# A change to a kernel

A Trainium2 kernel in raw Bass. Each change is traced through the code before it is run; then its result is given, and at the end why.

## The inputs

From the reference program:

~~~python
kernel_name = 'mk_hybrid_d1_jaxref_r8_9868c2'
~~~

The reference program's inputs, by name, type and shape:

~~~text
L0_attn_a_x: float32 [2, 1024, 128]
L0_attn_a_W_query: float32 [128, 128]
L0_attn_a_W_key: float32 [128, 128]
L0_attn_a_W_value: float32 [128, 128]
L0_attn_a_W_proj: float32 [128, 128]
L0_attn_a_b_proj: float32 [128]
L0_attn_b_in_proj_w: float32 [384, 128]
L0_attn_b_in_proj_b: float32 [384]
L0_attn_b_out_w: float32 [128, 128]
L0_attn_b_out_b: float32 [128]
L0_ffn_Wr: float32 [8, 128]
L0_ffn_br: float32 [8]
L0_ffn_Wl1: float32 [8, 128, 512]
L0_ffn_bl1: float32 [8, 512]
L0_ffn_Wl2: float32 [8, 256, 128]
L0_ffn_bl2: float32 [8, 128]
L0_ffn_biases_N: float32 [8]
~~~

## The kernel

This version passes the check below. Parts that the changes do not touch are left out, as marked.

~~~python
from contextlib import ExitStack
import concourse.bass as bass
from concourse import mybir
F32 = mybir.dt.float32
BF16 = mybir.dt.bfloat16
F32R = mybir.dt.float32r
ALU = mybir.AluOpType
ACT = mybir.ActivationFunctionType
AX = mybir.AxisListType
P = 128
BATCH, TOKENS, DIM = 2, 1024, 128
ROLL = 32
TILES = TOKENS // P
QUADS = BATCH * 2
QT = 4
QCOLS = QT * P
EPS = 1e-5
A_HEADS, A_DIM = 16, 8
GROUP = 4
GROUPS = A_HEADS // GROUP
UNITS = BATCH * GROUPS
PARTS = 3
PAIR_ROWS = PARTS * PARTS * A_DIM
MAX_ROWS_FROM = PAIR_ROWS + PARTS
SCORE_ROWS = MAX_ROWS_FROM + PARTS
VCOLS = A_DIM + 1
A_SCALE = float(A_DIM) ** -0.5
EXPERTS, HID = 8, 256
B_HEADS, B_DIM, WIN = 8, 16, 64
B_PAIRS = B_HEADS // 2
WINS_PER_QUAD = QCOLS // WIN
B_SCALE = float(B_DIM) ** -0.5
NEG_BIG = -1e30
NEG_HUGE = -3e38
STEPS = []
for _c in range(2):
    for _j in range(4 * _c + 4):
        _q = max(P * _j, QCOLS * _c)
        STEPS.append((_c, _j, _q, QCOLS * (_c + 1) - _q))
N_STEPS = len(STEPS)
DIAG = [s for s, (c, j, q, w) in enumerate(STEPS) if q == P * j]
LAST_STEP = [3, N_STEPS - 1]
ROUNDS = []
for _i in range(TILES):
    for _h in range(GROUP):
        for _kc in range(1 + (_i >= QT)):
            ROUNDS.append((_i, _h, _kc, min(QCOLS, P * (_i + 1) - QCOLS * _kc)))
N_ROUNDS = len(ROUNDS)
HALF_ROUNDS = QT * GROUP
RING = 3
PV_AFTER = 3
AHEAD = 3
def stage_plan():
    plan = [("S1", r) for r in range(AHEAD)]
    work = sum(w for _, _, _, w in ROUNDS) / sum(GROUP * w for _, _, _, w in STEPS)
    r, done1, done2 = AHEAD, sum(ROUNDS[r][3] for r in range(AHEAD)), 0
    maxed = False
    def rounds_until(goal):
        nonlocal r, done1
        while r < N_ROUNDS and done1 < goal:
            plan.append(("S1", r))
            done1 += ROUNDS[r][3]
            r += 1
    for s in range(N_STEPS):
        for h in range(GROUP):
            plan.append(("S2", GROUP * s + h))
            done2 += STEPS[s][3]
            if (s, h) == (0, 1):
                plan.append(("CTX_PREV", 1))
            if (s, h) == (1, 0):
                plan.append(("MAX", 1))
            if h == PV_AFTER and s >= 1:
                plan.append(("PV", s - 1))
                if s - 1 == LAST_STEP[0]:
                    plan.append(("CTX_COPY", 0))
                if s - 1 == LAST_STEP[0] + 1:
                    plan.append(("CTX", 0))
            rounds_until(done2 * work)
        if not maxed and r >= HALF_ROUNDS + RING and s >= 7:
            plan.append(("MAX_NEXT", 0))
            maxed = True
    rounds_until(1 << 30)
    plan += [("PV", N_STEPS - 1), ("CTX_COPY", 1)]
    return plan
PLAN = stage_plan()
EARLY = {4: "NORM", 12: "TURN", 16: "ROUTER", 24: "ROUTER_EXP", 38: "WEIGHTS"}
ITEMS = [(n, f) for n in range(EXPERTS) for f in range(2)]
TURN_AT = 4
X_LOW_AT = 5
ROUTE_AT = 6
ROUTE_EXP_AT = 8
WEIGHTS_AT = 14
DOWN_LAG = 3
FINISH_AT = (1, 3, 5, 7)
Y_TURN_AT = DOWN_LAG + 1
Y_ADD_AT = Y_TURN_AT + 1
K_ACT, K_DVE, K_POOL = range(0, 4), range(4, 6), range(6, 8)
FIRST_QK_AT, FIRST_K_AT, FIRST_V_AT = 8, 9, 14
def b_plan():
    plan = [("STEPS", 2 * QUADS + 1)]
    pairs = QUADS * QT
    for t in range(pairs + 5):
        c, j = t // QT + 1, t % QT
        if t < pairs:
            plan.append(("S", t))
        for kind, lag in (("T", 2), ("O", 4), ("W", 3), ("Y", 5)):
            if 0 <= t - lag < pairs:
                plan.append((kind, t - lag))
        if t < pairs:
            plan.append(("E", t))
        if t >= 5 and (t - 5) % QT == QT - 1:
            plan.append(("ADD", (t - 5) // QT))
        if c < QUADS:
            plan += [[], [("NORM", 2 * QUADS + c)], [("QK", c), ("K_MASK", 2 * c)],
                     [("K_MASK", 2 * c + 1), ("V", c)]][j]
            if j == QT - 1 and c + 1 < QUADS:
                plan.append(("STEPS", 2 * QUADS + c + 1))
        plan += {9: [("STEPS", 3 * QUADS)], 12: [("NORM", 3 * QUADS), ("ROUTER", 0)],
                 15: [("ROUTER_EXP", 0)], 19: [("WEIGHTS", 0)]}.get(t, [])
    return plan
B_PLAN = b_plan()
class Chain:
    def __init__(self, eng, sem):
        self.eng, self.sem, self.n = eng, sem, 0
    def add(self, ins):
        self.n += 1
        return ins.then_inc(self.sem, 1)
    def settle(self):
        if self.n:
            self.eng.wait_ge(self.sem, self.n)
def build(nc, x, w_q, w_k, w_v, w_proj, b_proj, b_in_wt, b_in_b, b_in_b_t, b_out_wt, b_out_b,
          wr_t, br, wl1, bl1_t, wl2, bl2, biases, ident, ident_bf, causal, key_rows,
          expert_rows, head_mask, order, out):
    with ExitStack() as ctx:
        def sb(name, shape, dt=F32):
            return ctx.enter_context(nc.sbuf_tensor(name, shape, dt))
        def sem(name):
            return ctx.enter_context(nc.semaphore(name))
        q_dram = nc.dram_tensor("q_parts", [BATCH, 2, A_HEADS, 2 * PARTS - 1, A_DIM, QCOLS], BF16).ap()
        k_dram = nc.dram_tensor("k_parts", [BATCH, A_HEADS, PARTS, A_DIM, TOKENS], BF16).ap()
        xs = sb("x_rolled", [P, BATCH * TILES, DIM])
        xn = sb("x_normed", [P, QT, DIM])
        xn_t = sb("x_normed_t", [P, BATCH, TOKENS + ROLL])
        ident_s = sb("ident_s", [P, P])
        ident_b = sb("ident_b", [P, P], BF16)
        causal_s = sb("causal_s", [P, P], BF16)
        wa = sb("attn_a_weights", [P, 4, DIM])
        bproj_s = sb("bproj_s", [P, DIM])
        stats = sb("stats", [P, QT, 6])
        mv = sb("mean_var", [P, QT, 2])
        var_eps = sb("var_eps", [P, QT])
        minus_half = sb("minus_half", [P, QT])
        rstd = sb("rstd", [P, QT])
        v_s = sb("v_ones", [P, BATCH * TILES, A_HEADS, VCOLS])
        neg_max = sb("neg_max", [P, 2, GROUP, TILES])
        max_joined = sb("max_joined", [P, GROUP, QT])
        max_rest = sb("max_rest", [P, GROUP, QT])
        max_parts = sb("max_parts", [P, PARTS, GROUP, QT], BF16)
        max_t = sb("max_t", [PARTS * GROUP * QT, P], BF16)
        ctx_s = sb("ctx_s", [P, QCOLS])
        ctx_rec = sb("ctx_rec", [P, QT, GROUP])
# ... lines 162 to 171 left out
        with ExitStack() as early:
            region = early.enter_context(nc.sbuf_tensor("stacked_q_k", [P, BATCH, A_HEADS * TOKENS], F32))
            probs = early.enter_context(nc.sbuf_tensor("probs", [P, 2, GROUP, QCOLS], F32))
            scratch = early.enter_context(nc.sbuf_tensor("scratch", [P, 8, QCOLS], F32))
# ... lines 176 to 184 left out
        before = nc.sbuf_bytes_remaining
# ... lines 186 to 222 left out
        ps = ctx.enter_context(nc.psum_tensor("ps", [P, 8, QCOLS], F32))
        MISC = 7
# ... lines 225 to 311 left out
        def rolled(dram, b):
            full = TILES - 1
            yield (xs[:, b * TILES:b * TILES + full, :],
                   dram[b, ROLL:ROLL + full * P, :].rearrange("(t p) d -> p t d", p=P))
            yield xs[0:P - ROLL, b * TILES + full, :], dram[b, ROLL + full * P:TOKENS, :]
            yield xs[P - ROLL:P, b * TILES + full, :], dram[b, 0:ROLL, :]
        def quad_cols(c):
            return c // 2, ROLL + (c % 2) * QCOLS
        def b_banks(c):
            return (MISC, 6) if c == 0 else (0, 1)
        def norm_bank(g):
            return 0 if g in (QUADS, 3 * QUADS) else MISC
        def norm_steps(dve, chain, g):
            c = g % QUADS
            if g < QUADS:
                dve.wait_ge(s_x, 96)
            chain.settle()
            for t in range(QT):
                chain.add(nc.vector.bn_stats(stats[:, t, :], xs[:, c * QT + t, :]))
                yield
            chain.settle()
            for t in range(QT):
                chain.add(nc.vector.bn_aggr(mv[:, t, :], stats[:, t, :]))
                yield
            chain.settle()
            if g:
                dve.wait_ge(s_std, g)
            nc.vector.tensor_scalar_add(var_eps[:], mv[:, :, 1], EPS).then_inc(s_var, 1)
            yield
            dve.wait_ge(s_std, g + 1)
            if g:
                dve.wait_ge(s_norm_t, g)
            for t in range(QT):
                nc.vector.tensor_scalar(xn[:, t, :], xs[:, c * QT + t, :], mv[:, t, 0:1], rstd[:, t:t + 1],
                                        ALU.subtract, ALU.mult).then_inc(s_normed, 1)
                yield
        def norm_dve(dve, chain, g):
            for _ in norm_steps(dve, chain, g):
                pass
        def norm_pool(pool, g):
            pool.wait_ge(s_var, g + 1)
            if g:
                pool.wait_ge(s_normed, QT * g)
            nc.gpsimd.tensor_tensor(rstd[:], var_eps[:], minus_half[:], ALU.pow).then_inc(s_std, 1)
        def norm_pe(pe, g, bank=MISC):
            pe.wait_ge(s_normed, QT * (g + 1))
            for t in range(QT):
                ins = nc.tensor.transpose(ps[:, bank, t * P:(t + 1) * P], xn[:, t, :], ident_s[:])
            ins.then_inc(s_norm_t, 1)
        def norm_copy(act, g, r=None, bank=MISC):
            b, col = quad_cols(g % QUADS)
            act.wait_ge(s_norm_t, g + 1)
            if r is not None:
                if r >= 2:
                    act.wait_ge(s_up, 2 * len(ITEMS) * (r - 1))
                nc.scalar.copy(xh[:, r % 2, :], ps[:, bank, :]).then_inc(s_xh, 1)
            nc.scalar.copy(xn_t[:, b, col:col + QCOLS], ps[:, bank, :]).then_inc(s_xt, 1)
            if g < QUADS and g % 2:
                nc.scalar.copy(xn_t[:, b, 0:ROLL], ps[:, MISC, QCOLS - ROLL:QCOLS]).then_inc(s_xt, 1)
        PARTS_OUT = 2 * 16 * (3 * PARTS - 1)
        def xt_count(g):
            return g + 1 + (2 if g >= 3 else 1 if g >= 1 else 0)
        block = ctx.enter_context(nc.Block())
        def load_late(sp):
# ... lines 376 to 390 left out
        def load_w2(sp):
            sp.wait_ge(s_wlo, 4)
            for f in range(2):
                sp.dma_start(scratch[:, 0:4, :].rearrange("p a (n f d) -> p (a n) f d", n=2, f=2)[:, :, f, :],
                             wl2[:, f * P:(f + 1) * P, :].rearrange("n h d -> h n d")).then_inc(s_w2, 16)
        W_PIECES = EXPERTS + EXPERTS // 2
        def w_piece(m):
            if m < EXPERTS:
                return scratch[:, m, :], w1_hi[:, m, :], w1_lo[:, m, :]
            e = slice(2 * (m - EXPERTS), 2 * (m - EXPERTS) + 2)
            raw = scratch[:, m - EXPERTS, :].rearrange("p (n f d) -> p n f d", n=2, f=2)
            return raw, w2_hi[:, e], w2_lo[:, e]
        def w_piece_at(u, sh):
            s, h = divmod(sh, GROUP)
            plain = [t for t in range(N_STEPS) if t not in DIAG]
            if u > GROUPS and h == GROUP - 1 and s in plain:
                m = (u - GROUPS - 1) * len(plain) + plain.index(s)
                return m if m < W_PIECES else None
            return None
        @block.sync
# ... lines 411 to 424 left out
            def store_parts(b):
                for half in range(2):
                    cols = slice(half * QCOLS, (half + 1) * QCOLS)
                    sp.wait_ge(s_part3, 4 * b + 2 * half + 1)
                    for n in range(2 * PARTS - 1):
                        sp.dma_start(q_dram[b, half, :, n], part_s[:, 0, half, n % PARTS, :]).then_inc(s_parts_out, 16)
                    sp.wait_ge(s_part3, 4 * b + 2 * half + 2)
                    for n in range(PARTS):
                        sp.dma_start(k_dram[b, :, n, :, cols], part_s[:, 1, half, n, :]).then_inc(s_parts_out, 16)
            def load_rows(b):
                sp.wait_ge(s_parts_out, PARTS_OUT * (b + 1))
                for n, hs in enumerate((slice(0, GROUP), slice(GROUP, A_HEADS))):
                    for i in range(PARTS):
                        rows = slice(i * PARTS * A_DIM, (i + 1) * PARTS * A_DIM)
                        sp.dma_start(k_rows[b][rows, hs, :], k_dram[b].rearrange("h n d t -> (n d) h t")[:, hs, :])\
                            .then_inc(s_rows[b][n], 16)
                        for half in range(2):
                            sp.dma_start(q_rows[b][rows, half, hs, :],
                                         q_dram[b, half].rearrange("h n d t -> (n d) h t")
                                         [i * A_DIM:(i + PARTS) * A_DIM, hs, :]).then_inc(s_rows[b][n], 16)
# ... lines 445 to 464 left out
        W_ALL = 16 * 13
        @block.gpsimd
        def _(pool):
            chain = Chain(pool, s_pool)
            chain.add(nc.gpsimd.memset(minus_half[:], -0.5))
            chain.settle()
            norm_pool(pool, 0)
            norm_pool(pool, 1)
            nc.gpsimd.memset(v_s[:, :, :, A_DIM:VCOLS], 1.0).then_inc(s_ones, 1)
            for n in range(2 * QUADS):
                if n == QUADS:
                    norm_pool(pool, 2)
                    norm_pool(pool, 3)
                pool.wait_ge(s_part2, n + 1)
                p = part_s[:, n % 2, n // 2 % 2]
                nc.gpsimd.tensor_tensor(p[:, 2, :], rest_s[:, n % 2, :], p[:, 1, :], ALU.subtract).then_inc(s_part3, 1)
            def max_parts_of(u, half):
                n = 2 * u + half
                if half:
                    pool.wait_ge(s_joined, u + 1)
                else:
                    pool.wait_ge(s_s1_read, N_ROUNDS * u + HALF_ROUNDS)
                if n:
                    pool.wait_ge(s_maxt, n)
                m = neg_max[:, 0, :, QT * half:QT * half + QT]
                if half:
# ... lines 491 to 497 left out
                nc.gpsimd.tensor_tensor(max_parts[:, 2], max_rest[:], max_parts[:, 1], ALU.subtract).then_inc(s_maxp, 1)
                pool.wait_ge(s_maxp, n + 1)
            def mask_of(u, s):
                d = len(DIAG) * u + DIAG.index(s)
                pool.wait_ge(s_probs, GROUP * (N_STEPS * u + s + 1))
                tile = probs[:, s % 2, :, 0:P]
                nc.gpsimd.affine_select(out=tile, in_=tile, compare_op=ALU.is_ge, fill=0.0, base=0,
                                        pattern=[[0, GROUP], [1, P]], channel_multiplier=-1).then_inc(s_masked, 1)
            max_parts_of(0, 0)
            for u in range(UNITS):
                max_parts_of(u, 1)
                for kind, n in PLAN:
                    if kind == "S2" and n % GROUP == GROUP - 1 and n // GROUP in DIAG:
                        mask_of(u, n // GROUP)
                    if kind == "S2" and u == UNITS - 1 and EARLY.get(n) == "NORM":
                        norm_pool(pool, QUADS)
                    if kind == "S2" and w_piece_at(u, n) is not None:
                        m = w_piece_at(u, n)
                        raw, hi, lo = w_piece(m)
                        pool.wait_ge(s_whi, m + 1)
                        nc.gpsimd.tensor_tensor(lo, raw, hi.bitcast(F32), ALU.subtract).then_inc(s_wlo, 1)
                    if kind == "MAX_NEXT" and u + 1 < UNITS:
                        max_parts_of(u + 1, 0)
            def b_k_mask(c, heads):
                pool.wait_ge(s_bk1, c + 1)
                if c >= 2:
                    pool.wait_ge(s_bs, QT * (c - 1))
                for h in heads:
                    nc.gpsimd.tensor_scalar(bk_s[:, c % 2, h, :], bk1_s, mask_s[:, h:h + 1], None, ALU.mult)\
                        .then_inc(s_bkp, 1)
            def expert_items(f_index, items):
                for i in items:
                    if f_index == QUADS - 1 and i - FIRST_K_AT - 2 in (0, 2):
                        b_k_mask(0, [K_POOL[(i - FIRST_K_AT - 2) // 2]])
                    k = len(ITEMS) * f_index + i
                    pool.wait_ge(s_gate, k + 1)
                    pool.wait_ge(s_wide_c, k // 2 + 1)
                    if k >= 2:
                        pool.wait_ge(s_lo, k - 1)
                    nc.gpsimd.tensor_tensor(hidden[:, k % 2, :], gated[:, k % 2, :], ew_wide[:, (k // 2) % 2, :],
                                            ALU.mult).then_inc(s_hid, 1)
            pool.wait_ge(s_w, W_ALL)
            pool.wait_ge(s_wlo, W_PIECES)
            pool.wait_ge(s_pv, N_STEPS * UNITS)
            chain.add(nc.gpsimd.memset(b_vbd, 0.0))
            chain.add(nc.gpsimd.tensor_scalar(mask_bias, mask_s, b_bin[:, 1:2], None, ALU.mult))
            chain.add(nc.gpsimd.tensor_scalar(b_bout, b_bout, 2.0, None, ALU.mult))
            chain.settle()
            nc.gpsimd.memset(b_mx, 0.0).then_inc(s_late, 1)
            def moe(g0, r0):
                for c in range(QUADS):
                    expert_items(r0 + c, (0, 1))
                    if c + 1 < QUADS or g0 == QUADS:
                        norm_pool(pool, g0 + c + 1)
                    expert_items(r0 + c, range(2, len(ITEMS)))
            moe(QUADS, 0)
            for kind, n in B_PLAN:
                if kind == "STEPS":
                    norm_pool(pool, n)
                if kind == "K_MASK" and n % 2 == 0:
                    b_k_mask(n // 2, K_POOL)
            moe(3 * QUADS, QUADS)
        @block.scalar
        def _(act):
            def parts_act(n):
                act.wait_ge(s_qk_psum, n + 1)
                if n >= 4:
                    act.wait_ge(s_parts_out, PARTS_OUT)
                p = part_s[:, n % 2, n // 2 % 2]
                nc.scalar.copy(p[:, 0, :], ps[:, n % 2, :]).then_inc(s_part1, 1)
            def parts_act2(n):
                act.wait_ge(s_rest, n + 1)
                nc.scalar.copy(part_s[:, n % 2, n // 2 % 2, 1, :], rest_s[:, n % 2, :]).then_inc(s_part2, 1)
            def v_act(c):
                act.wait_ge(s_v_psum, c + 1)
                nc.scalar.copy(v_s[:, c * QT:(c + 1) * QT, :, 0:A_DIM],
                               ps[:, 2 + c % 2, :].rearrange("p (t h d) -> p t h d", t=QT, h=A_HEADS)).then_inc(s_v, 1)
            for b in range(BATCH):
                for g in (2 * b, 2 * b + 1):
                    norm_copy(act, g)
                for k in range(2):
                    parts_act(4 * b + 2 * k)
                    parts_act(4 * b + 2 * k + 1)
                    parts_act2(4 * b + 2 * k)
                    parts_act2(4 * b + 2 * k + 1)
                    v_act(2 * b + k)
            def max_copy(u, half):
                n = 2 * u + half
                act.wait_ge(s_maxt, n + 1)
                if n:
                    act.wait_ge(s_maxd, 16 * n)
                nc.scalar.copy(max_t[:], max_bank(ps)).then_inc(s_maxc, 1)
            def exps(u, sh):
                s, h = divmod(sh, GROUP)
                c, j, q, w = STEPS[s]
                k = N_STEPS * u + s
                if k >= 2 and h == 0:
                    act.wait_ge(s_pv, k - 1)
                n = GROUP * k + h
                act.wait_ge(s_s2, n + 1)
                nc.scalar.activation(probs[:, s % 2, h, 0:w], ps[:, RING + n % RING, 0:w], ACT.Exp,
                                     scale=A_SCALE).then_inc(s_probs, 1)
            def ctx_copy(u, half):
                n = 2 * u + half
                act.wait_ge(s_pv, N_STEPS * u + LAST_STEP[half] + 1)
                if n:
                    act.wait_ge(s_ctx_t, n)
                nc.scalar.copy(ctx_s[:], ps[:, 6, :]).then_inc(s_ctx_copied, 1)
            def ctx_finish(b, halves=(0, 1)):
                for k in halves:
                    act.wait_ge(s_ctxf_t, 2 * b + k + 1)
                    if b and k == 0:
                        act.wait_ge(s_proj, 2)
                    bank = k if b == 0 else 6
                    nc.scalar.copy(ctx_t[:, k * QCOLS:(k + 1) * QCOLS], ps[:, bank, :]).then_inc(s_ctxf, 1)
                    if k == 0:
                        nc.scalar.copy(ctx_t[:, TOKENS:TOKENS + ROLL], ps[:, bank, 0:ROLL]).then_inc(s_ctxf, 1)
            def router_exp(g, r):
                act.wait_ge(s_rshift, r + 1)
                nc.scalar.activation(r_s[5], r_s[4], ACT.Exp).then_inc(s_rexp, 1)
            def ew_copy(r, banks=(MISC, MISC - 1)):
                act.wait_ge(s_ew_t, r + 1)
                nc.scalar.copy(ew_rows[0:PARTS * EXPERTS, r % 2, :], ew_bank(ps, banks[0])).then_inc(s_ew_c, 1)
                nc.scalar.copy(ew_t[0:EXPERTS, r % 2, :], ps[0:EXPERTS, banks[1], :]).then_inc(s_ew_c, 1)
            max_copy(0, 0)
            for u in range(UNITS):
                for kind, n in PLAN:
                    if kind == "S2":
                        exps(u, n)
                        m = w_piece_at(u, n)
                        if m is not None:
                            if m < EXPERTS:
                                act.wait_ge(s_w1, 16)
                            else:
                                act.wait_ge(s_w2, 32)
                            raw, hi, _ = w_piece(m)
                            nc.scalar.copy(hi, raw).then_inc(s_whi, 1)
                        early = EARLY.get(n) if u == UNITS - 1 else None
                        if early == "TURN":
                            norm_copy(act, QUADS, 0, 0)
                        if early == "ROUTER_EXP":
                            router_exp(QUADS, 0)
                        if early == "WEIGHTS":
                            ew_copy(0, (0, 1))
                    if kind == "MAX":
# ... lines 643 to 649 left out
            def b_q_copy(c):
                act.wait_ge(s_bqk, 2 * c + 1)
                if c >= 2:
                    act.wait_ge(s_bs, QT * (c - 1))
                nc.scalar.activation(bq_s[:, c % 2, :], ps[:, b_banks(c)[0], :], ACT.Identity, bias=b_bin[:, 0:1])\
                    .then_inc(s_bq_c, 1)
            def b_k_copy(c):
                act.wait_ge(s_bqk, 2 * c + 2)
                if c:
                    act.wait_ge(s_bkp, len(K_POOL) * c)
                    act.wait_ge(s_bkd, len(K_DVE) * c)
                nc.scalar.activation(bk1_s, ps[:, b_banks(c)[1], :], ACT.Identity, bias=b_bin[:, 1:2]).then_inc(s_bk1, 1)
            def b_k_mask(c, heads):
                for h in heads:
                    nc.scalar.activation(bk_s[:, c % 2, h, :], ps[:, b_banks(c)[1], :], ACT.Identity,
                                         bias=mask_bias[:, h:h + 1], scale=mask_s[:, h:h + 1]).then_inc(s_bk_c, 1)
            def high(k):
                act.wait_ge(s_hid, k + 1)
                if k >= 3:
                    act.wait_ge(s_down, k - 2)
                nc.scalar.copy(hid_hi[:, k % 3, :], hidden[:, k % 2, :]).then_inc(s_hi, 1)
            def expert_items(f, pieces):
                for i, (n, half) in enumerate(ITEMS):
                    k = len(ITEMS) * f + i
                    if i == DOWN_LAG and f % QUADS:
                        y_copy(f - 1)
                    if half == 0:
                        e = k // 2
                        act.wait_ge(s_wide, e + 1)
                        if e >= 2:
                            act.wait_ge(s_hid, 2 * (e - 1))
                        nc.scalar.copy(ew_wide[:, e % 2, :], ps[:, 4, :]).then_inc(s_wide_c, 1)
                    act.wait_ge(s_up, 2 * k + 1)
                    if k >= 2:
                        act.wait_ge(s_gate, k - 1)
                    nc.scalar.activation(silu_s[:, k % 2, :], ps[:, 2 * (k % 2), :], ACT.Silu,
                                         bias=bl1_s[:, n, half:half + 1]).then_inc(s_silu, 1)
                    if i or f % QUADS:
                        high(k - 1)
                    if i in pieces:
                        pieces[i]()
            def y_copy(f):
                act.wait_ge(s_down, len(ITEMS) * (f + 1))
                if f:
                    act.wait_ge(s_y_t, f)
                nc.scalar.copy(y_s, ps[:, 5, :]).then_inc(s_y_c, 1)
            def moe(g0, r0):
                for c in range(QUADS):
                    pieces = {}
                    if c + 1 < QUADS:
                        pieces = {TURN_AT: lambda c=c: norm_copy(act, g0 + c + 1, r0 + c + 1),
                                  ROUTE_EXP_AT: lambda c=c: router_exp(g0 + c + 1, r0 + c + 1),
                                  WEIGHTS_AT: lambda c=c: ew_copy(r0 + c + 1)}
                    elif g0 == QUADS:
                        pieces = {TURN_AT: lambda: norm_copy(act, 2 * QUADS), FIRST_QK_AT: lambda: b_q_copy(0),
                                  FIRST_K_AT: lambda: b_k_copy(0)}
                        for h in K_ACT:
                            pieces[FIRST_K_AT + 1 + h] = lambda h=h: b_k_mask(0, [h])
                    if r0 + c == 0:
                        pieces[FINISH_AT[0]] = lambda: ctx_finish(1, (0,))
                        pieces[FINISH_AT[1]] = lambda: ctx_finish(1, (1,))
                    expert_items(r0 + c, pieces)
                high(len(ITEMS) * (r0 + QUADS) - 1)
                y_copy(r0 + QUADS - 1)
            act.wait_ge(s_late, 1)
            moe(QUADS, 0)
            def b_exp(p):
                act.wait_ge(s_bshift, p + 1)
                nc.scalar.activation(b_p[:, p % 3], b_p[:, p % 3], ACT.Exp, scale=B_SCALE).then_inc(s_bexp, 1)
            def b_pt_copy(p):
                act.wait_ge(s_bpt, p + 1)
                if p >= 2:
                    act.wait_ge(s_bo, p - 1)
                nc.scalar.copy(b_pt[:, p % 2], ps[:, 4, :].rearrange("p (g q) -> p g q", g=B_PAIRS)).then_inc(s_bpt_c, 1)
            def b_ot_copy(p):
                act.wait_ge(s_bot, p + 1)
                if p >= 2:
                    act.wait_ge(s_by, p - 1)
                nc.scalar.copy(b_ot[:, p % 2, :], ps[:, MISC, 0:P]).then_inc(s_bot_c, 1)
            for kind, n in B_PLAN:
                if kind == "NORM":
                    norm_copy(act, n, QUADS if n == 3 * QUADS else None, norm_bank(n))
                if kind == "QK":
                    b_q_copy(n)
                    b_k_copy(n)
                if kind == "K_MASK":
                    b_k_mask(n // 2, K_ACT[2 * (n % 2):2 * (n % 2) + 2])
                if kind == "E":
# ... lines 738 to 740 left out
                if kind == "O":
                    b_ot_copy(n)
                if kind == "ROUTER_EXP":
                    router_exp(3 * QUADS, QUADS)
                if kind == "WEIGHTS":
                    ew_copy(QUADS, (0, 1))
            moe(3 * QUADS, QUADS)
        @block.vector
        def _(dve):
# ... lines 750 to 760 left out
            def row_max(u, r):
                i, h, kc, w = ROUNDS[r]
                n = N_ROUNDS * u + r
                dve.wait_ge(s_s1, n + 1)
                if u and r == 0:
                    dve.wait_ge(s_maxp, 2 * u)
                nc.vector.tensor_reduce(neg_max[:, kc, h, i:i + 1], ps[:, n % RING, 0:w], AX.X, ALU.max,
                                        negate=True).then_inc(s_s1_read, 1)
                if r == N_ROUNDS - 1:
                    dve.wait_ge(s_s1_read, n + 1)
                    nc.vector.tensor_tensor(max_joined[:], neg_max[:, 0, :, QT:TILES], neg_max[:, 1, :, QT:TILES],
                                            ALU.min).then_inc(s_joined, 1)
# ... lines 773 to 788 left out
            def project(b, halves=(0, 1)):
                for k in halves:
                    c = 2 * b + k
                    dve.wait_ge(s_proj, c + 1)
                    x4 = xs[:, c * QT:(c + 1) * QT, :]
                    chain.settle()
                    nc.vector.tensor_tensor(x4, ps[:, k + 1 if b == 0 else 6, :].rearrange("p (t d) -> p t d", t=QT), x4, ALU.add)\
                        .then_inc(s_proj_read, 1)
                    dve.wait_ge(s_proj_read, c + 1)
                    chain.add(nc.vector.tensor_tensor(x4, x4, bproj_s[:].unsqueeze(1).to_broadcast([P, QT, DIM]), ALU.add))
            def x_low_steps(g, r):
                b, col = quad_cols(g % QUADS)
                dve.wait_ge(s_xt, xt_count(g))
                dve.wait_ge(s_xh, r + 1)
                if r >= 2:
                    dve.wait_ge(s_up, 2 * len(ITEMS) * (r - 1))
                nc.vector.tensor_tensor(xl[:, r % 2, :], xn_t[:, b, col:col + QCOLS], xh[:, r % 2, :].bitcast(F32),
                                        ALU.subtract).then_inc(s_xl, 1)
                yield
# ... lines 808 to 899 left out
            def route(g, r, bank=MISC):
                for _ in route_steps(g, r, bank):
                    pass
            for r in range(N_ROUNDS):
                row_max(0, r)
            for u in range(UNITS):
                for kind, n in PLAN:
# ... lines 907 to 910 left out
                    if kind == "CTX_PREV" and u % GROUPS:
                        ctx_norm(u - 1, 1)
                    early = EARLY.get(n) if kind == "S2" and u == UNITS - 1 else None
                    if early == "NORM":
                        norm_dve(dve, chain, QUADS)
                    if early == "ROUTER":
                        dve.wait_ge(s_w, W_ALL)
                        for _ in x_low_steps(QUADS, 0):
# ... lines 919 to 924 left out
            def low(k):
                dve.wait_ge(s_hi, k + 1)
                if k >= 3:
                    dve.wait_ge(s_down, k - 2)
                nc.vector.tensor_tensor(hid_lo[:, k % 3, :], hidden[:, k % 2, :], hid_hi[:, k % 3, :].bitcast(F32),
                                        ALU.subtract).then_inc(s_lo, 1)
            def b_v(c):
                for k in range(2):
                    dve.wait_ge(s_bv, 2 * c + k + 1)
                    if c >= 2:
                        dve.wait_ge(s_bo, QT * (c - 1))
                    for e in range(2):
                        lanes = slice(WIN * e, WIN * (e + 1))
                        src = ps[lanes, b_banks(c)[k], :].rearrange("p (w g e d) -> p w g e d", w=4, g=B_PAIRS, e=2)[:, :, :, e, :]
                        bias = b_bv[lanes, :].rearrange("p (g e d) -> p g e d", g=B_PAIRS, e=2)[:, :, e, :]
                        for w in range(4):
                            nc.vector.tensor_tensor(b_vbd[lanes, c % 2, 4 * k + w, :, e * B_DIM:(e + 1) * B_DIM],
                                                    src[:, w], bias, ALU.add).then_inc(s_bv_c, 1)
            def b_k_mask(c, heads):
                dve.wait_ge(s_bk1, c + 1)
                if c >= 2:
                    dve.wait_ge(s_bs, QT * (c - 1))
                for h in heads:
                    nc.vector.tensor_scalar(bk_s[:, c % 2, h, :], bk1_s, mask_s[:, h:h + 1], None, ALU.mult)\
                        .then_inc(s_bkd, 1)
            def expert_items(f, between):
                def take(i):
                    for steps, first, count in between:
                        if i >= first:
                            for _ in range(count):
                                if next(steps, "end") == "end":
                                    break
                for i, (n, half) in enumerate(ITEMS):
                    k = len(ITEMS) * f + i
                    dve.wait_ge(s_silu, k + 1)
                    dve.wait_ge(s_up, 2 * k + 2)
                    if k >= 2:
                        dve.wait_ge(s_hid, k - 1)
                    nc.vector.scalar_tensor_tensor(out=gated[:, k % 2, :], in0=ps[:, 2 * (k % 2) + 1, :],
                                                   scalar=bl1_s[:, n, 2 + half:3 + half], in1=silu_s[:, k % 2, :],
                                                   op0=ALU.add, op1=ALU.mult).then_inc(s_gate, 1)
                    take(i)
                    if i or f % QUADS:
                        low(k - 1)
                        take(i)
                    if i == Y_ADD_AT and f % QUADS:
                        y_add(f - 1)
                    if f == 0 and i in FINISH_AT[2:]:
                        project(1, (FINISH_AT.index(i) - 2,))
                    if f == QUADS - 1 and i - FIRST_K_AT - 1 in range(len(K_DVE)):
                        b_k_mask(0, [K_DVE[i - FIRST_K_AT - 1]])
                    if f == QUADS - 1 and i == FIRST_V_AT + 1:
                        b_v(0)
                for steps, _, _ in between:
                    for _ in steps:
                        pass
            def y_add(f):
                dve.wait_ge(s_y_t, f + 1)
                x4 = xs[:, (f % QUADS) * QT:(f % QUADS + 1) * QT, :]
                chain.settle()
                nc.vector.tensor_tensor(x4, ps[:, 6, :].rearrange("p (t d) -> p t d", t=QT), x4, ALU.add)\
                    .then_inc(s_added, 1)
                dve.wait_ge(s_added, f + 1 + (QUADS if f >= QUADS else 0))
            def moe(g0, r0):
                for c in range(QUADS):
                    between = []
                    if c + 1 < QUADS:
                        between = [(norm_steps(dve, chain, g0 + c + 1), 0, 2),
                                   (x_low_steps(g0 + c + 1, r0 + c + 1), X_LOW_AT, 1),
                                   (route_steps(g0 + c + 1, r0 + c + 1), ROUTE_AT, 2)]
                    elif g0 == QUADS:
                        between = [(norm_steps(dve, chain, 2 * QUADS), 0, 2)]
                    expert_items(r0 + c, between)
                low(len(ITEMS) * (r0 + QUADS) - 1)
                y_add(r0 + QUADS - 1)
            dve.wait_ge(s_late, 1)
            moe(QUADS, 0)
            def b_shift(p, take):
                dve.wait_ge(s_bs, p + 1)
                s = ps[:, 2 + p % 2, :].rearrange("p (h k) -> p h k", h=B_HEADS)
                if p >= 3:
                    dve.wait_ge(s_bpt, p - 2)
                chain.add(nc.vector.tensor_reduce(b_mx[:, p % 2], s, AX.X, ALU.max))
                max_at = chain.n
                take(2)
                dve.wait_ge(s_dve, max_at)
                nc.vector.tensor_tensor(b_p[:, p % 3], s, b_mx[:, p % 2].unsqueeze(2).to_broadcast([P, B_HEADS, WIN]),
                                        ALU.subtract).then_inc(s_bshift, 1)
            def b_sums(p, take):
                dve.wait_ge(s_bexp, p + 1)
                if p >= 4:
                    dve.wait_ge(s_bo_n, p - 3)
                chain.add(nc.vector.tensor_reduce(b_sum[:, p % 4], b_p[:, p % 3], AX.X, ALU.add))
                sum_at = chain.n
                take(2)
                dve.wait_ge(s_dve, sum_at)
                chain.add(nc.vector.reciprocal(b_rec[:, p % 4], b_sum[:, p % 4]))
                rec_at[p] = chain.n
            rec_at = {}
            def b_norm(p):
                dve.wait_ge(s_bo, p + 1)
                dve.wait_ge(s_dve, rec_at[p])
                if p >= 2:
                    dve.wait_ge(s_bot, p - 1)
                nc.vector.tensor_tensor(b_o[:, p % 2, :].rearrange("p (h d) -> p h d", h=B_HEADS),
                                        ps[:, 6, 0:DIM].rearrange("p (h d) -> p h d", h=B_HEADS),
                                        b_rec[:, p % 4].unsqueeze(2).to_broadcast([P, B_HEADS, B_DIM]),
                                        ALU.mult).then_inc(s_bo_n, 1)
            def b_add(c):
                dve.wait_ge(s_by, QT * (c + 1))
                x4 = xs[:, c * QT:(c + 1) * QT, :]
                chain.settle()
                chain.add(nc.vector.scalar_tensor_tensor(out=x4, in0=ps[:, 5, :].rearrange("p (t d) -> p t d", t=QT),
                                                         scalar=2.0, in1=x4, op0=ALU.mult, op1=ALU.add))
                chain.settle()
                nc.vector.tensor_tensor(x4, x4, b_bout.unsqueeze(1).to_broadcast([P, QT, DIM]), ALU.add)\
                    .then_inc(s_added, 1)
                dve.wait_ge(s_added, QUADS + c + 1)
            steps = iter(())
            def take(count):
                for _ in range(count):
                    next(steps, None)
            for kind, n in B_PLAN:
                if kind == "STEPS":
                    steps = norm_steps(dve, chain, n)
                if kind in ("NORM", "WEIGHTS"):
                    for _ in steps:
                        pass
                if kind == "ROUTER":
                    for _ in x_low_steps(3 * QUADS, QUADS):
                        pass
                    steps = route_steps(3 * QUADS, QUADS, 0)
                if kind == "V":
                    b_v(n)
                if kind == "K_MASK" and n % 2 == 0:
                    b_k_mask(n // 2, K_DVE)
                if kind == "S":
# ... lines 1062 to 1073 left out
        def _(pe):
# ... lines 1075 to 1116 left out
            def turn_max(u, half):
                n = 2 * u + half
                pe.wait_ge(s_maxp, n + 1)
                if half == 0 and u:
                    pe.wait_ge(s_ctx_n, 2 * (u - 1) + 1)
                if half and u:
                    pe.wait_ge(s_ctx_n, 2 * u)
                if n:
                    pe.wait_ge(s_maxc, n)
                nc.tensor.transpose(max_bank(ps), max_parts[:].rearrange("p a h t -> p (a h t)"), ident_b[:])\
                    .then_inc(s_maxt, 1)
            def score_keys(u, sh):
                s, h = divmod(sh, GROUP)
                c, j, q, w = STEPS[s]
                b, hg = divmod(u, GROUPS)
                if sh == 0:
# ... lines 1133 to 1141 left out
            def weigh_values(u, s):
                c, j, q, w = STEPS[s]
                b, hg = divmod(u, GROUPS)
                pe.wait_ge(s_probs, GROUP * (N_STEPS * u + s + 1))
                if s in DIAG:
                    pe.wait_ge(s_masked, len(DIAG) * u + DIAG.index(s) + 1)
                if j == 0 and (u or c):
                    pe.wait_ge(s_ctx_copied, 2 * u + c)
# ... lines 1150 to 1154 left out
            def turn_ctx(u, half):
                n = 2 * u + half
                pe.wait_ge(s_ctx_copied, n + 1)
                if n:
                    pe.wait_ge(s_ctx_n, n)
                if half == 0:
                    pe.wait_ge(s_maxc, 2 * u + 2)
                else:
                    pe.wait_ge(s_maxc, min(2 * u + 3, 2 * UNITS))
                for t in range(QT):
                    ins = nc.tensor.transpose(ps[:, MISC, t * P:(t + 1) * P], ctx_s[:, t * P:(t + 1) * P], ident_s[:])
                ins.then_inc(s_ctx_t, 1)
            def turn_context(b, k, bank):
                for t in range(QT):
                    ins = nc.tensor.transpose(ps[:, bank, t * P:(t + 1) * P], ctx_tok[:, k * QT + t, :], ident_s[:])
                ins.then_inc(s_ctxf_t, 1)
            def project_context(b, k, bank):
                for t in range(QT):
                    col = ROLL + (k * QT + t) * P
                    ins = nc.tensor.matmul(ps[:, bank, t * P:(t + 1) * P], ctx_t[:, col:col + P], wa[:, 3, :],
                                           start=True, stop=True)
                ins.then_inc(s_proj, 1)
            def finish_batch_0():
                pe.wait_ge(s_ctx_n, 2 * GROUPS)
                pe.wait_ge(s_s1_read, N_ROUNDS * (GROUPS + 1))
                for k in range(2):
                    turn_context(0, k, k)
                pe.wait_ge(s_ctxf, 3)
                for k in range(2):
                    project_context(0, k, k + 1)
                pe.wait_ge(s_proj_read, 2)
            def finish_batch_1(step):
# ... lines 1187 to 1189 left out
                if step < 2:
                    if step:
                        pe.wait_ge(s_ctxf, 3 + 2)
                    turn_context(1, k, 6)
                else:
                    if k == 0:
                        pe.wait_ge(s_ctxf, 3 + 3)
# ... lines 1197 to 1199 left out
            def router(g, r, bank=MISC):
                b, col = quad_cols(g % QUADS)
                pe.wait_ge(s_xt, xt_count(g))
                for t in range(QT):
                    ins = nc.tensor.matmul(ps[:, bank, t * EXPERTS:(t + 1) * EXPERTS],
                                           xn_t[:, b, col + t * P:col + (t + 1) * P], wr_s, start=True, stop=True)
                ins.then_inc(s_router, 1)
            def turn_weights(g, r, banks=(MISC, MISC - 1)):
                pe.wait_ge(s_ew, r + 1)
                rows = ew_bank(ps, banks[0])
                for t in range(QT):
                    nc.tensor.transpose(rows[:, t * P:(t + 1) * P], ew_parts[:, t].rearrange("p q n -> p (q n)"), ident_b[:])
                if r == 1:
                    pe.wait_ge(s_proj_read, 4)
                if r > QUADS or 2 <= r < QUADS:
                    pe.wait_ge(s_added, max(r - 1, QUADS) + QUADS if r >= QUADS else r - 1)
                for t in range(QT):
                    ins = nc.tensor.transpose(ps[0:EXPERTS, banks[1], t * P:(t + 1) * P], r_s[8][:, t, :], ident_s[:])
                ins.then_inc(s_ew_t, 1)
# ... lines 1219 to 1250 left out
            def products(dst, w_hi, w_lo, v_hi, v_lo, start, stop):
                nc.tensor.matmul(dst, w_lo, v_hi, start=start, stop=False)
                nc.tensor.matmul(dst, w_hi, v_lo, start=False, stop=False)
                return nc.tensor.matmul(dst, w_hi, v_hi, start=False, stop=stop)
            def expert_items(f, pieces):
                pe.wait_ge(s_ew_c, 2 * (f + 1))
                pe.wait_ge(s_xl, f + 1)
                def down(k):
                    i = k % len(ITEMS)
                    n, half = ITEMS[i]
                    pe.wait_ge(s_lo, k + 1)
                    products(ps[:, 5, :], w2_hi[:, n, half, :], w2_lo[:, n, half, :], hid_hi[:, k % 3, :],
                             hid_lo[:, k % 3, :], False, i == len(ITEMS) - 1).then_inc(s_down, 1)
                for i, (n, half) in enumerate(ITEMS):
                    k = len(ITEMS) * f + i
                    if half == 0:
                        if k:
                            pe.wait_ge(s_wide_c, k // 2)
                        nc.tensor.matmul(ps[:, 4, :], exp_rows[:, n, :], ew_rows[0:PARTS * EXPERTS, f % 2, :],
                                         start=True, stop=True).then_inc(s_wide, 1)
                    if k >= 2:
                        pe.wait_ge(s_gate, k - 1)
                    for s in range(2):
                        h = s * HID + half * P
                        products(ps[:, 2 * (k % 2) + s, :], w1_hi[:, n, h:h + P], w1_lo[:, n, h:h + P],
                                 xh[:, f % 2, :], xl[:, f % 2, :], True, True).then_inc(s_up, 1)
                    if i == DOWN_LAG:
                        if f:
                            pe.wait_ge(s_y_c, f)
                        if f == QUADS:
                            pe.wait_ge(s_added, 2 * QUADS)
                        nc.tensor.matmul(ps[:, 5, :], bl2_s[0:EXPERTS, :], ew_t[0:EXPERTS, f % 2, :], start=True, stop=False)
                    if i >= DOWN_LAG or f % QUADS:
                        down(k - DOWN_LAG)
                    if i == Y_TURN_AT and f % QUADS:
                        finish_y(f - 1)
                    if f == 0 and i in FINISH_AT:
                        finish_batch_1(FINISH_AT.index(i))
                    if i in pieces:
                        pieces[i]()
                if f % QUADS == QUADS - 1:
                    for k in range(len(ITEMS) * (f + 1) - DOWN_LAG, len(ITEMS) * (f + 1)):
                        down(k)
                    finish_y(f)
            def b_qk(c):
                b, col = quad_cols(c)
                pe.wait_ge(s_xt, xt_count(2 * QUADS + c))
                if c >= 2:
                    pe.wait_ge(s_bv_c, 16 * c)
                if c == 0:
                    pe.wait_ge(s_added, QUADS - 1)
                for s in range(2):
                    nc.tensor.matmul(ps[:, b_banks(c)[s], :], b_win[:, s * DIM:(s + 1) * DIM],
                                     xn_t[:, b, col:col + QCOLS], start=True, stop=True).then_inc(s_bqk, 1)
            def b_v(c):
                b, col = quad_cols(c)
                for k in range(2):
                    if k == 0:
                        pe.wait_ge(s_bq_c, c + 1)
                    else:
                        pe.wait_ge(s_bk1, c + 1)
                        pe.wait_ge(s_bk_c, len(K_ACT) * (c + 1))
                    for w in range(4):
                        at_col = col + (4 * k + w) * WIN
# ... lines 1315 to 1319 left out
            def finish_y(f):
                pe.wait_ge(s_y_c, f + 1)
                if f == QUADS - 1:
                    pe.wait_ge(s_bv_c, 16)
                if f % QUADS < QUADS - 1:
                    pe.wait_ge(s_ew_c, 2 * (f + 2))
                for t in range(QT):
                    ins = nc.tensor.transpose(ps[:, 6, t * P:(t + 1) * P], y_s[:, t * P:(t + 1) * P], ident_s[:])
                ins.then_inc(s_y_t, 1)
            def moe(g0, r0):
                for c in range(QUADS):
                    pieces = {}
                    if c + 1 < QUADS:
                        pieces = {TURN_AT: lambda c=c: norm_pe_after(pe, g0 + c + 1, r0 + c),
                                  ROUTE_AT - 1: lambda c=c: router(g0 + c + 1, r0 + c + 1),
                                  WEIGHTS_AT: lambda c=c: turn_weights(g0 + c + 1, r0 + c + 1)}
                    elif g0 == QUADS:
                        pieces = {TURN_AT: lambda c=c: norm_pe_after(pe, g0 + c + 1, r0 + c),
                                  FIRST_QK_AT: lambda: b_qk(0), FIRST_V_AT: lambda: b_v(0)}
                    expert_items(r0 + c, pieces)
            def norm_pe_after(pe, g, r):
                pe.wait_ge(s_ew_c, 2 * (r + 1))
                norm_pe(pe, g)
            pe.wait_ge(s_late, 1)
            moe(QUADS, 0)
            def scores(p):
                c, t = divmod(p, QT)
                if t == 0:
                    pe.wait_ge(s_bq_c, c + 1)
                    pe.wait_ge(s_bk_c, len(K_ACT) * (c + 1))
                    pe.wait_ge(s_bkp, len(K_POOL) * (c + 1))
                    pe.wait_ge(s_bkd, len(K_DVE) * (c + 1))
                if p >= 2:
                    pe.wait_ge(s_bshift, p - 1)
# ... lines 1354 to 1359 left out
            def turn_probs(p):
                pe.wait_ge(s_bexp, p + 1)
                if p:
                    pe.wait_ge(s_bpt_c, p)
                for g2 in range(B_PAIRS):
                    ins = nc.tensor.transpose(ps[:, 4, g2 * P:(g2 + 1) * P],
                                              b_p[:, p % 3, 2 * g2:2 * g2 + 2, :].rearrange("p h k -> p (h k)"), ident_s[:])
                ins.then_inc(s_bpt, 1)
            def weigh(p):
                c, t = divmod(p, QT)
                pe.wait_ge(s_bpt_c, p + 1)
                pe.wait_ge(s_bv_c, 16 * c + 16)
                if p:
                    pe.wait_ge(s_bo_n, p)
                for g2 in range(B_PAIRS):
                    for e in range(2):
                        ins = nc.tensor.matmul(ps[WIN * e:WIN * (e + 1), 6, g2 * 32:(g2 + 1) * 32],
                                               b_pt[:, p % 2, g2, WIN * e:WIN * (e + 1)], b_vbd[:, c % 2, 2 * t + e, g2, :],
                                               start=True, stop=True)
                ins.then_inc(s_bo, 1)
            def turn_out(p, free):
                pe.wait_ge(s_bo_n, p + 1)
                if p:
                    pe.wait_ge(s_bot_c, p)
                pe.wait_ge(s_xt, free)
                nc.tensor.transpose(ps[:, MISC, 0:P], b_o[:, p % 2, :], ident_s[:]).then_inc(s_bot, 1)
            def out_proj(p):
                c, t = divmod(p, QT)
                pe.wait_ge(s_bot_c, p + 1)
                if t == 0:
                    pe.wait_ge(s_added, QUADS + c)
                nc.tensor.matmul(ps[:, 5, t * DIM:(t + 1) * DIM], b_ot[:, p % 2, :], b_wout,
                                 start=True, stop=True).then_inc(s_by, 1)
# ... lines 1393 to 1421 left out
def max_bank(ps):
    return ps[0:PARTS * GROUP * QT, 7, 0:P // 2].bitcast(BF16)
def ew_bank(ps, bank):
    return ps[0:PARTS * EXPERTS, bank, 0:QCOLS // 2].bitcast(BF16)
def constants():
    import numpy as np
    def bf(a):
        bits = np.ascontiguousarray(a, np.float32).view(np.uint32)
        return ((bits + 0x7FFF + ((bits >> 16) & 1)) >> 16).astype(np.uint16)
    def split(a):
        parts = []
        for _ in range(PARTS):
            parts.append(bf(a))
            a = a - (parts[-1].astype(np.uint32) << 16).view(np.float32)
        return np.stack(parts)
# ... lines 1437 to 1446 left out
    return {
        "ident": np.eye(P, dtype=np.float32), "ident_bf": bf(np.eye(P)), "causal": causal,
        "key_rows": key_rows, "expert_rows": bf(rows.reshape(PARTS * EXPERTS, EXPERTS, P)), "head_mask": mask,
        "order": np.tile(np.arange(EXPERTS, 0, -1, dtype=np.float32), (P, 1)),
    }
def kernel(**inputs):
# ... lines 1453 to 1469 left out
    for name, v in arrays.items():
        v = np.ascontiguousarray(v)
        feed[f"in_{name}"] = v
        ap = nc.dram_tensor(f"in_{name}", v.shape, mybir.dt.from_np(v.dtype), kind="ExternalInput").ap()
        args[name] = ap.bitcast(BF16) if v.dtype == np.uint16 else ap
    out = nc.dram_tensor("out_x", (BATCH, TOKENS, DIM), F32, kind="ExternalOutput").ap()
# ... lines 1476 to 1479 left out
~~~

## The check

Each version is built for the chip and then run in the instruction-level simulator with its race detector on. The run must end, and the outputs must be finite and agree with the reference within bounds. A version can fail by a data race, a semaphore race, a deadlock, NaN or inf, wrong values, a read of memory that it has not written, or a refusal by the build. The simulator fills memory that was never written with NaN and refuses most reads of bytes that still belong to an earlier tile.

## Change 1, to the kernel above

~~~diff
--- before.py
+++ after.py
@@ -96,8 +96,9 @@
 Y_ADD_AT = Y_TURN_AT + 1
 K_ACT, K_DVE, K_POOL = range(0, 4), range(4, 6), range(6, 8)
 FIRST_QK_AT, FIRST_K_AT, FIRST_V_AT = 8, 9, 14
+SECOND_NORM_AT = 8
 def b_plan():
-    plan = [("STEPS", 2 * QUADS + 1)]
+    plan = []
     pairs = QUADS * QT
     for t in range(pairs + 5):
         c, j = t // QT + 1, t % QT
@@ -111,12 +112,10 @@
         if t >= 5 and (t - 5) % QT == QT - 1:
             plan.append(("ADD", (t - 5) // QT))
         if c < QUADS:
-            plan += [[], [("NORM", 2 * QUADS + c)], [("QK", c), ("K_MASK", 2 * c)],
-                     [("K_MASK", 2 * c + 1), ("V", c)]][j]
-            if j == QT - 1 and c + 1 < QUADS:
-                plan.append(("STEPS", 2 * QUADS + c + 1))
-        plan += {9: [("STEPS", 3 * QUADS)], 12: [("NORM", 3 * QUADS), ("ROUTER", 0)],
-                 15: [("ROUTER_EXP", 0)], 19: [("WEIGHTS", 0)]}.get(t, [])
+            plan += [[("NORM", 2 * QUADS + c), ("STEPS", (2 if c + 1 < QUADS else 3) * QUADS + (c + 1) % QUADS)],
+                     [("QK", c), ("K_MASK", 2 * c)], [("K_MASK", 2 * c + 1)], [("V", c)]][j]
+        plan += {12: [("NORM", 3 * QUADS), ("ROUTER", 0)],
+                 14: [("ROUTER_EXP", 0)], 18: [("WEIGHTS", 0)]}.get(t, [])
     return plan
 B_PLAN = b_plan()
 class Chain:
@@ -549,7 +548,12 @@
                     expert_items(r0 + c, (0, 1))
                     if c + 1 < QUADS or g0 == QUADS:
                         norm_pool(pool, g0 + c + 1)
-                    expert_items(r0 + c, range(2, len(ITEMS)))
+                    last = c + 1 == QUADS and g0 == QUADS
+                    some = SECOND_NORM_AT + 4 if last else len(ITEMS)
+                    expert_items(r0 + c, range(2, some))
+                    if last:
+                        norm_pool(pool, g0 + c + 2)
+                    expert_items(r0 + c, range(some, len(ITEMS)))
             moe(QUADS, 0)
             for kind, n in B_PLAN:
                 if kind == "STEPS":
@@ -993,7 +997,8 @@
                                    (x_low_steps(g0 + c + 1, r0 + c + 1), X_LOW_AT, 1),
                                    (route_steps(g0 + c + 1, r0 + c + 1), ROUTE_AT, 2)]
                     elif g0 == QUADS:
-                        between = [(norm_steps(dve, chain, 2 * QUADS), 0, 2)]
+                        between = [(norm_steps(dve, chain, 2 * QUADS), 0, 2),
+                                   (norm_steps(dve, chain, 2 * QUADS + 1), SECOND_NORM_AT, 2)]
                     expert_items(r0 + c, between)
                 low(len(ITEMS) * (r0 + QUADS) - 1)
                 y_add(r0 + QUADS - 1)
~~~

### Trace

1. Hunks in order.
 - Constants and `b_plan`: adds `SECOND_NORM_AT = 8`. The opening `("STEPS", 9)` goes. NORM moves from j=1 to j=0 with the next STEPS beside it, QK moves to j=1, the second K_MASK to j=2 and V to j=3. ROUTER_EXP goes to t=14 and WEIGHTS to t=18.
 - Pool `moe`: for the last f of the first pass, the items are split at `some = SECOND_NORM_AT + 4`, with `norm_pool(pool, g0 + c + 2)` between. This touches `var_eps`, `rstd`, s_var, s_std.
 - DVE `moe`: `between` gets a second generator, `norm_steps(dve, chain, 2 * QUADS + 1)`, from item 8, two steps per take. This touches `stats`, `mv`, `var_eps`, `xn`, s_var, s_std, s_normed.

2. New plan by hand. `plan += [[("NORM", 2 * QUADS + c), ("STEPS", (2 if c + 1 < QUADS else 3) * QUADS + (c + 1) % QUADS)], ...][j]`.
 - t=0 (c=1): NORM 9, STEPS 10.
 - t=4 (c=2): NORM 10, STEPS 11.
 - t=8 (c=3): NORM 11, STEPS 3*4 + 0 = 12.
 - t=12 (c=4): NORM 12 and ROUTER.

 Together with norm 9 in `moe`, Pool meets 9, 10, 11, 12 once each and in order, so s_std numbering stays consistent.

3. Does norm 12 read `xs` of quad 0 before `b_add(0)` has changed it? ADD 0 falls at t=8, since (8-5)%4 = 3. It is appended before the j=0 entries of that trip. `b_add` ends with `dve.wait_ge(s_added, QUADS + c + 1)`, and the generator's body first runs later. Closed by that wait.

4. Does norm 9 read quad 1 while it is stale? `y_add(1)` runs at f=2, item 5, and ends in a wait on s_added. Norm 9 starts at f=3, item 8. That order holds.

5. Which s_std value does norm 9 need? `norm_pool` increments it once per call: g=0..3 at the start, 4 in the EARLY entry, 5..8 in the first `moe`. That makes 9 before norm 9, so s_std reaches 10 only through the new `norm_pool(pool, 4 + 3 + 2)`. In `norm_steps` with g=9, the lines are `dve.wait_ge(s_std, g)` (9), then the `var_eps` write incrementing s_var, a yield, and `dve.wait_ge(s_std, g + 1)` (10).

6. Yields of one generator: four for `bn_stats` (1 to 4), four for `bn_aggr` (5 to 8), one for the `var_eps` write (9), four for `xn` (10 to 13). The tenth `next` meets the wait for s_std >= 10.

7. Takes per item on DVE at f=3. The loop has `take(i)` after the gate, then `if i or f % QUADS:` with `low(k - 1)` and `take(i)`. As f % 4 = 3, every item has two takes of two steps, four steps in all.
 - Norm 8, starting at item 0: steps 1-4 at item 0, 5-8 at item 1, 9 and 10 in the first take of item 2. It ends in the first take of item 3, so the two generators do not overlap in `stats` or `mv`.
 - Norm 9, starting at item 8: item 8 gives 1-4, item 9 gives 5-8, and the first take of item 10 gives 9 and 10.

 At item 10, then, DVE issues the gate for k = 48 + 10 = 58 (s_gate = 59), writes `var_eps` (s_var = 10) and waits for s_std >= 10. The instructions of item 11 stand behind that wait in the DVE stream.

8. Where does Pool stand when it must answer? For norm 8 it does `expert_items(r0 + c, (0, 1))` and then `norm_pool(pool, 8)`. It needs the gates of items 0 and 1, which DVE issues before its wait at item 2. That margin is start plus two items.

 For norm 9, `some = SECOND_NORM_AT + 4` = 12, so `expert_items(r0 + c, range(2, some))` covers items 2 to 11 before `norm_pool(pool, 9)`. Item 10: k = 58 needs s_gate >= 59, which is issued, and s_lo >= 57, which `low(56)` gives at item 9. Item 11: k = 59 needs `pool.wait_ge(s_gate, k + 1)`, that is s_gate >= 60.

9. Can s_gate reach 60? The only printed increment is the `scalar_tensor_tensor` in DVE's `expert_items`, one per item. The increment for k = 59 belongs to item 11, behind the wait of step 7. Pool's `norm_pool(9)` stands behind its item 11. DVE waits for Pool's s_std = 10, and Pool waits for DVE's s_gate = 60. Neither engine's stream has another way past: each issues its own waits in program order, and the Trainium skill's VectorE and GpSimd queues are FIFO. This is a cycle on every schedule.

10. Could some other step loosen the counts? `take` breaks off only on "end", and norm 9 does not end before step 13, so no step is skipped. The `chain.settle()` calls inside add waits only on s_dve, which DVE itself increments. At i=11 Pool also has `b_k_mask(0, [K_POOL[0]])`, which waits for s_bk1 >= 1. Whether or not that is met, Pool does not get past item 11. ACT and PE cannot help either, since neither increments s_gate or s_std in the printed lines; none of the left-out functions named is a second source that the passing count of s_std would allow.

11. Remaining places, briefly. On DVE, NORM 9 at t=0 drains `iter(())`, which is harmless because norm 9's steps were meant to be issued in `moe`. ROUTER_EXP at t=14 and WEIGHTS at t=18 depend on `route_steps`, which is left out, so their margins are not traced. They lie after the point of the cycle.

12. Weighing. The new plan order, the s_std numbering and the `xs` reads hold. The Pool split at 12 does not match the DVE pace: DVE needs the reply in item 10, and Pool gives it only after item 11. The cycle is in the first `moe` pass, before any B_PLAN entry runs, and does not depend on timing. The forecast is a deadlock.

Verdict before the run: it deadlocks (chance of passing: 3 in 100).

### Result

The version deadlocked.

~~~text
DeadlockException: Deadlock detected!
simulate(): machine quiescent with 40 timeline(s) still parked — deadlock:
  core 0 I-199: parked on SemWait { wait: SyncWait { sync_type: semaphore, id: 170, ant_name: Some("y_added"), wait_mode: sem_ge_imm, wait_value: Some(12), wait_reg: None }, receive_overhead_ns: 0 }
  core 0 I-2663: parked on SemWait { wait: SyncWait { sync_type: semaphore, id: 158, ant_name: Some("item_hidden_ready"), wait_mode: sem_ge_imm, wait_value: Some(60), wait_reg: None }, receive_overhead_ns: 4 }
  core 0 I-5159: parked on SemWait { wait: SyncWait { sync_type: semaphore, id: 107, ant_name: Some("rstd_ready"), wait_mode: sem_ge_imm, wait_value: Some(10), wait_reg: None }, receive_overhead_ns: 11 }
  core 0 I-810: parked on SemWait { wait: SyncWait { sync_type: semaphore, id: 155, ant_name: Some("item_gated"), wait_mode: sem_ge_imm, wait_value: Some(60), wait_reg: None }, receive_overhead_ns: 8 }
  core 0 I-9856: parked on SemWait { wait: SyncWait { sync_type: semaphore, id: 160, ant_name: Some("item_hidden_low_part"), wait_mode: sem_ge_imm, wait_value: Some(58), wait_reg: None }, receive_overhead_ns: 29 }
[cut]
~~~

## Trying a fix

Steps 7 to 9 found this cycle: `rstd_ready` at 10 is the DVE's wait in item 10, and `item_gated` at 60 is Pool's in item 11. Pool must reach `norm_pool(9)` before item 11; a split after item 9 mirrors norm 8's two-item lead.

~~~diff
--- before.py
+++ after.py
@@ -550,5 +550,5 @@
                         norm_pool(pool, g0 + c + 1)
                     last = c + 1 == QUADS and g0 == QUADS
-                    some = SECOND_NORM_AT + 4 if last else len(ITEMS)
+                    some = SECOND_NORM_AT + 2 if last else len(ITEMS)
                     expert_items(r0 + c, range(2, some))
                     if last:
~~~

Pool now answers after item 9. The DVE gate of item 10 needs only s_hid >= 57, given by item 8, so s_var reaches 10 and Pool can raise s_std to 10. Pool's mask items 11 and 13 are now both in the second range. The remaining risk is the new B_PLAN, which the cycle hid: `route_steps` and the PE loop are left out, so the earlier ROUTER_EXP and WEIGHTS are unproved. The printed waits look consistent. Chance of passing: 86 in 100.

The patched version passed the check.

The run confirms that with `some` at 10 the cycle is gone and the moved `B_PLAN` entries also pass; it was not run on a chip. The patch cures the fault and keeps the early norm 9; Pool's items 10 and 11 now stand behind its wait for s_var >= 10. The forecast's "needs only s_hid >= 57" is incomplete: the gate also waits for s_silu >= 59 and s_up >= 118. `SECOND_NORM_AT + 3` would, by the printed waits, break the cycle too, untested.

## Why change 1 failed

The rule comes from the code: each engine issues its waits in program order, so an answer must not stand behind work that the asking engine issues only after its own wait.

Before the change, the DVE began norm 9 only in `B_PLAN`, after it had issued every gate of the first `moe`, so Pool could always reach its reply.

A chip would be harmed too: both waits are in the kernel's own streams (not run).

The trace in hindsight. Steps 5 to 9 decided it, and they hold: nine s_std increments before norm 9, its tenth step in item 10, and Pool's reply behind item 11.

One detail of step 1 is false: V does not move to j=3. It stood there before the change, beside the second K_MASK, and stays there. No later step rests on it.

Step 10 left open whether Pool passes `b_k_mask` at item 11. The result settles it. ACT and PE also ask for item_gated 60, but only at item 13, and in item 12 ACT must first pass its wait for item_hidden_ready 60 and PE its wait for item_hidden_low_part 58, both of which are listed as parked. So the parked wait for item_gated 60 is Pool's `pool.wait_ge(s_gate, k + 1)` at item 11, and it stands after that mask. Step 10's remark that no left-out function is a second source was a guess; the deadlock bears it out.

Step 11 left the margins of the moved ROUTER_EXP and WEIGHTS untraced because `route_steps` is not printed. The patched version keeps those moves and passes.

To carry over. When a step generator is interleaved into one engine's item loop and another engine answers it at a fixed item, count the steps per item to find the item of the blocking wait. Then check that the answering engine needs nothing issued after that wait before it answers.
